# Two-batch network: decayed attention, sampled attention, experts, cross attention, quantised feed-forward

A Trainium2 kernel in raw Bass, and a series of changes to it. Each change is traced through the code, then its result is given.

The kernel runs two batches of 512 tokens through several layers with one hand-written instruction stream per engine, ordered against each other only by semaphores. TensorE projects and multiplies into eight PSUM banks, ScalarE and VectorE evacuate them, and Pool computes the reciprocal deviations of the norms and the bf16 splits in `kvS`. The first layer multiplies scores by `decay` into `aT`; the second turns predicted offsets into one-hot matrices and gathers keys and values in a loop of `SAMPLES` steps, with batch 1's `prepare` steps and batch 0's `settle` steps placed beside it. Two large spaces, `shared` and `scratch`, are carved several times, so that buffers of later phases lie on the words of earlier ones. In this kernel such reuse is safe only where a semaphore chain puts the last read before the next write.

## The inputs

The reference program's inputs, by name, type and shape:

~~~text
x: float32 [2, 512, 128]
ctx_1024: float32 [2, 77, 128]
mask_BxS2_if0: int32 [2, 77]
L0_attn_Wk: float32 [128, 128]
L0_attn_bk: float32 [128]
L0_attn_Wv: float32 [128, 128]
L0_attn_bv: float32 [128]
L0_attn_Wq: float32 [128, 128]
L0_attn_bq: float32 [128]
L0_attn_Wo: float32 [128, 128]
L0_attn_bo: float32 [128]
L0_xattn_Wk: float32 [128, 128]
L0_xattn_bk: float32 [128]
L0_xattn_Wv: float32 [128, 128]
L0_xattn_bv: float32 [128]
L0_xattn_Wq: float32 [128, 128]
L0_xattn_bq: float32 [128]
L0_xattn_Woff: float32 [80, 128]
L0_xattn_boff: float32 [80]
L0_xattn_Wo: float32 [128, 128]
L0_xattn_bo: float32 [128]
L0_ffn_gate_W: float32 [8, 128]
L0_ffn_w1_e: float32 [8, 128, 512]
L0_ffn_w3_e: float32 [8, 128, 512]
L0_ffn_w2_e: float32 [8, 512, 128]
L0_ffn_w1_s: float32 [8, 128, 64]
L0_ffn_w3_s: float32 [8, 128, 64]
L0_ffn_w2_s: float32 [8, 64, 128]
L1_attn_context: float32 [2, 256, 128]
L1_attn_Wqkvu: float32 [512, 128]
L1_attn_bqkvu: float32 [512]
L1_attn_Wout: float32 [128, 128]
L1_attn_bout: float32 [128]
L1_attn_theta: float32 [16, 1, 8]
L1_attn_ln_w: float32 [128]
L1_attn_ln_b: float32 [128]
L1_xattn_Wq: float32 [128, 128]
L1_xattn_bq: float32 [128]
L1_xattn_Aq: float32 [16, 128]
L1_xattn_Bq: float32 [128, 16]
L1_xattn_Wf: float32 [256, 128]
L1_xattn_bf: float32 [256]
L1_xattn_Af: float32 [16, 128]
L1_xattn_Bf: float32 [256, 16]
L1_xattn_Wp: float32 [128, 128]
L1_xattn_bp: float32 [128]
L1_xattn_Ap: float32 [16, 128]
L1_xattn_Bp: float32 [128, 16]
L1_ffn_w_gate: float32 [352, 128]
L1_ffn_w_up: float32 [352, 128]
L1_ffn_w_down: float32 [128, 352]
~~~

## The kernel

This version passes the check below. Parts that the changes do not touch are left out, as marked.

~~~python
import math
from contextlib import ExitStack
import numpy as np
import concourse.bass as bass
from concourse import mybir
F32 = mybir.dt.float32
BF16 = mybir.dt.bfloat16
I32 = mybir.dt.int32
F32R = mybir.dt.float32r
ALU = mybir.AluOpType
ACT = mybir.ActivationFunctionType
AX = mybir.AxisListType.X
P = 128
B, S, D = 2, 512, 128
NT = S // P
C = 77
H, HD = 16, 8
NK = 5
NO = H * NK
GO = NO // 2
CP = C + 1
E, F = 8, 512
FC = F // P
NE = E + 1
R = 16
RING = H + 4
FI = 352
QB = 16
DECAY, LR = 0.99, 0.01
EPS = 1e-5
ISQ = 1.0 / math.sqrt(HD)
A_COLS = dict(wk=0, wq=128, wv=256, wo=384, bk=512, bq=513, bv=514, n=515)
X_COLS = dict(wq=0, wkv=128, woff=384, wo=464, gate=592, bq=600, ctx=601, n=601 + B * C)
L_COLS = dict(wq=0, wkvu=128, wout=512, bq=640, theta=641, n=642)
E_COLS = dict(wq=0, wf=128, wp=384, bq=512, bk=513, n=514)
LORA_COLS = dict(aq=0, bq=128, af=256, bf=384, ap=640, bp=768, n=896)
ROWS = dict(xkv=0, abo=256, xq=384, xoff=512, xbo=592, lkvu=720, lout=1104, ev=1232, ep=1360, n=1488)
WQ_N = 6 * P + FI
TWO_PI = 2.0 * math.pi
PI_A = 6.28125
PI_B = float(np.float32(1.9353071795e-3) // 2.0 ** -21 * 2.0 ** -21)
PI_C = TWO_PI - PI_A - PI_B
PI_MAX = float(np.nextafter(np.float32(math.pi), np.float32(0)))
ROUND = 1.5 * 2.0 ** 23
HIGH_BITS = -4096
HALF_DOWN = 0.375 * 2.0 ** -23
def program(nc, d, out):
    with ExitStack() as ctx:
        def sb(name, shape, dt=F32):
            return ctx.enter_context(nc.sbuf_tensor(name, shape, dt))
        def sem(name):
            return ctx.enter_context(nc.semaphore(name))
        psum = ctx.enter_context(nc.psum_tensor("psum", [P, 8, 512], F32))
# ... lines 54 to 98 left out
        sinTok = sb("sinTok", [P, NT, D])
        ew = sb("ew", [P, 4 * D])
        ve = sb("ve", [C, B, H, HD + 1])
        peak = sb("peak", [P, 2, 4])
        total = sb("total", [P, 2, H])
        qamax = sb("qamax", [P, 3, WQ_N // QB])
        def carver(name, words):
            space = sb(name, [P, words])
            def carve(at, shape, dt=F32):
                n = int(np.prod(shape[1:]))
                size = n if dt != BF16 else (n + 1) // 2
                assert at + size <= words, (name, at + size)
                ap = space[0:shape[0], at:at + size]
                if dt != F32:
                    ap = ap.bitcast(dt)
                if len(shape) > 2:
                    names = [f"d{i}" for i in range(len(shape) - 1)]
                    ap = ap.rearrange(f"p ({' '.join(names)}) -> p {' '.join(names)}",
                                      **{k: v for k, v in zip(names[1:], shape[2:])})
                return ap, at + size
            return carve
        shared = carver("shared", 18016)
        aT, at = shared(0, [P, B, NT, S])
        vO, at = shared(at, [P, B, S])
        qT, at = shared(at, [P, B, S])
        decay, at = shared(at, [P, S])
        wa, at = shared(at, [P, A_COLS["n"]])
        lora, after_a = shared(at, [R, LORA_COLS["n"]])
        vSam, at = shared(0, [P, RING, NT, NK * 2 * HD])
        where, at = shared(at, [P, 4, NT, NO])
        whereI, at = shared(at, [P, NT, NO], I32)
        w01, at = shared(at, [P, B, H, NT, NK, 2])
        qTok, at = shared(at, [P, B, NT, D])
        digitsT, at = shared(at, [3 * GO + 2, B, 2, S], BF16)
        before_sel = at = max(at, after_a)
        sel, at = shared(at, [3 * GO + 2, GO, CP], BF16)
        kvF, at = shared(at, [CP, H, 2, 2, HD])
        kvR, at = shared(at, [CP, H, 2, 2, HD])
        kvS, at = shared(at, [CP, B, 3, H, 2, 2 * HD], BF16)
        oneHot, at = shared(at, [CP, 2, NK, S], BF16)
        rows, at = shared(at - 2560, [2, ROWS["n"]])
        selF, at = shared(at, [2 * E, E, P])
        lnw, at = shared(before_sel + 1560, [P, D])
        lnb, at = shared(at, [P, D])
        blockMask, at = shared(at, [P, P])
        causal, at = shared(at, [P, 4 * C])
        keT, at = shared(at, [P, B, C])
        xGate, _ = shared(before_sel, [P, 2, S])
        wguT, at = shared(before_sel + 1560 + 1024, [P, 6 * P])
        wdT, at = shared(at, [P, 3, D])
        gSilu, at = shared(before_sel + 1560 + 1024 + 1536, [P, 2, S])
        hidden, at = shared(at, [P, 2, S])
        qSilu, at = shared(0, [P, S])
        qCos, at = shared(at, [P, S])
        qSin, at = shared(at, [P, S])
        kSilu, at = shared(at, [P, NT, D])
        kCos, at = shared(at, [P, NT, D])
        kSin, at = shared(at, [P, NT, D])
        vTok, at = shared(at, [P, NT, D])
        uTok, at = shared(at, [P, NT, D])
        state, at = shared(at, [P, 2, D])
        kBlock, at = shared(at, [P, H, C])
        qe, at = shared(at, [P, S])
        prob, at = shared(at, [P, 3, 4, C])
        probT, at = shared(at, [C, 2, 4 * P])
        xq, at = shared(at, [P, NT, D])
        hq, at = shared(at, [P, 2, FI])
        hqT, at = shared(at, [P, 2, 3, P])
        assert at <= before_sel
        scratch = carver("scratch", 3 * WQ_N)
        qtW, _ = scratch(0, [P, 3, WQ_N])
        qt, at = scratch(0, [P, 3, S])
        sg, at = scratch(at, [P, 2, FI])
        hf, at = scratch(at, [P, 2, FI])
        digits, at = scratch(0, [P, NT * 2, P], BF16)
        beats, _ = scratch(0, [P, 2, NT, E * E])
        prod, at = scratch(at, [P, NT, NK * 2, HD])
        scores, at = scratch(at, [P, H, NT, NK * 2])
        small, at = scratch(at, [P, 4, H * NT, NK])
        tiny, at = scratch(at, [P, 3, NT * H])
        angle, turns = yT[:, 0, :], uTok.rearrange("p t k -> p (t k)")
        rowHigh, at = scratch(0, [2, ROWS["n"] - ROWS["abo"]])
        shares = sb("shares", [P, H * NT, NK, 2])
        def sems(names):
            return [sem(n) for n in names.split()]
        (ld_x, ld_attn, ld_decay, ld_const, ld_rows, ld_x0, ld_mask, ld_sel, ld_moe, ld_angle, ld_rot, ld_cross,
         ld_quant, stored) = sems("ld_x ld_attn ld_decay ld_const ld_rows ld_x0 ld_mask ld_sel ld_moe ld_angle "
                                  "ld_rot ld_cross ld_quant stored")
        dve_step, act_step, pool_step = sems("dve_step act_step pool_step")
        set_ready = sem("set_ready")
        ld_sele, m_sele = sems("ld_sele m_sele")
        rows_split = sem("rows_split")
        ln_moments, ln_rstd, ln_xn, ln_turned, ln_xT = (
            sems(f"ln_{name}0 ln_{name}1") for name in "moments rstd xn turned xT".split())
        a_fold, a_folded, a_proj, a_kq, a_v, a_scores, a_decayed, a_y = sems(
            "a_fold a_folded a_proj a_kq a_v a_scores a_decayed a_y")
        (x_sel, x_ctx, x_kv, x_kvf, x_kvs, x_q, x_qT, x_off, x_offread, x_qt, x_qtok, x_digits, x_turn, x_digT, x_dist,
         x_hotA, x_hotD, x_sampled, x_kread, x_vread, x_max, x_exp, x_shares, x_shared, x_ctxt, x_yturn, x_yT, x_y,
         x_done) = sems("x_sel x_ctx x_kv x_kvf x_kvs x_q x_qT x_off x_offread x_qt x_qtok x_digits x_turn x_digT "
                        "x_dist x_hotA x_hotD x_sampled x_kread x_vread x_max x_exp x_shares x_shared x_ctxt x_yturn "
                        "x_yT x_y x_done")
        (m_logits, m_sub, m_exp, m_gates, m_gturn, m_gT, m_bcast, m_xg, m_g, m_u, m_silu, m_h, m_out, m_accS,
         m_turn) = sems("m_logits m_sub m_exp m_gates m_gturn m_gT m_bcast m_xg m_g m_u m_silu m_h m_out m_accS m_turn")
        (l_angle, l_cs, l_csturn, l_cstok, l_q, l_qs, l_qrot, l_kvu, l_kvuread, l_kcos, l_ksin, l_state, l_masked,
         l_out, l_mom, l_rstd, l_z, l_zturn, l_zT, l_y) = sems(
            "l_angle l_cs l_csturn l_cstok l_q l_qs l_qrot l_kvu l_kvuread l_kcos l_ksin l_state l_masked l_out l_mom "
            "l_rstd l_z l_zturn l_zT l_y")
        (e_lora, e_weights, e_kv, e_kve, e_kb, e_q, e_qe, e_s, e_sub, e_exp, e_pt, e_pts, e_yh, e_ytok,
# ... lines 207 to 213 left out
        PREPARE, SETTLE, READY, TAIL = 11, 22, 18, 77
        CHUNKS = NE * FC
        EARLY, LATE = 38, 29
# ... lines 217 to 220 left out
        S_BANKS = ((4, 5), (0, 1, 2))
        PT_BANKS = ((6,), (3, 4))
        Y_BANKS = ((7,), (5, 6))
        GU_BANKS = (((4, 5),), ((0, 1), (2, 3)))
        HT_BANKS = ((6,), (4, 5))
        DOWN_BANKS = ((7,), (6, 7))
        XT_BANK = (7, 4)
        G_BANKS = ((1, 2), (1,))
        U_BANKS = ((4, 5), (2,))
        SPREAD_BANK = (6, 3)
# ... lines 231 to 236 left out
        Q_BANK, OFF_BANK, QTOK_BANK = (0, 3), (2, 3), (1, 3)
        ON_DVE = ((1, 4), (1,))
        def by_dve(i):
            return i % NK in ON_DVE[i // (NK * H)]
        SAMPLES, LAG = B * H * NK, 3
        ROTATIONS = (9, 10, 12, 14, 15, 16, 18, 20, 22)
        def beside_samples(i, prepare, settle):
            b, j = divmod(i, H * NK)
            if b == 0 and j % NK == NK - 1 and j // NK < PREPARE:
                prepare(1, j // NK)
            if b == 1 and j >= 4 and (j - 4) % 3 == 0 and (j - 4) // 3 < SETTLE:
                settle(0, (j - 4) // 3)
# ... lines 249 to 264 left out
        def _(sp):
            sp.dma_start(x[:, 0:NT, :], d["x"][:, 0:NT, :]).then_inc(ld_x, 16)
            sp.dma_start(x[:, NT:, :], d["x"][:, NT:, :]).then_inc(ld_x, 16)
            sp.dma_start(ident[:], d["ident"]).then_inc(ld_const, 16)
            sp.dma_start(wa[:], d["wa"]).then_inc(ld_attn, 16)
            sp.dma_start(rows[:], d["rows"]).then_inc(ld_rows, 16)
            sp.dma_start(selF[:], d["selE"]).then_inc(ld_sele, 16)
# ... lines 272 to 275 left out
            sp.dma_start(factor[:], d["factor"]).then_inc(ld_sel, 16)
            sp.dma_start(decay[:], d["decay"]).then_inc(ld_decay, 16)
            sp.dma_start(wl[:], d["wl"]).then_inc(ld_angle, 16)
            sp.dma_start(cosT[:], d["position"]).then_inc(ld_angle, 16)
# ... lines 280 to 282 left out
            sp.dma_start(we[:], d["we"]).then_inc(ld_cross, 16)
            sp.dma_start(lora[:], d["lora"]).then_inc(ld_cross, 16)
            sp.dma_start(headMask[:], d["headMask"]).then_inc(ld_cross, 16)
            sp.dma_start(lower[:], d["lower"]).then_inc(ld_moe, 16)
# ... lines 287 to 304 left out
        def _(pool):
            steps = [0]
            def link(ins):
                steps[0] += 1
                ins.then_inc(pool_step, 1)
                pool.wait_ge(pool_step, steps[0])
            def rstd_of(ready, n, b, done):
                pool.wait_ge(ready, n)
                link(pool.tensor_scalar(varEps[:, b, :], moments[:, b, :, 1], EPS, None, ALU.add))
                pool.tensor_tensor(rstd[:, b, :], varEps[:, b, :], minusHalf[:], ALU.pow).then_inc(done, 1)
            def norm(layer, b):
                rstd_of(ln_moments[b], layer + 1, b, ln_rstd[b])
            pool.memset(wquant[:, 5 * P:6 * P], 0.0).then_inc(set_ready, 1)
            link(pool.memset(minusHalf[:], -0.5))
            link(pool.memset(ve[:], 1.0))
            pool.memset(ones[:], 1.0).then_inc(set_ready, 1)
            link(pool.memset(ctxP[:], 0.0))
            for b in range(B):
                norm(0, b)
            pool.wait_ge(ld_x0, 32)
            pool.tensor_copy(ctxP[:, :, 1:C + 1],
                             wx[:, X_COLS["ctx"]:].rearrange("p (b c) -> p b c", b=B)).then_inc(x_ctx, 1)
            pool.wait_ge(ld_sel, 32)
            pool.wait_ge(ld_const, 16)
            rows_sel = 3 * GO + 2
            pool.tensor_tensor(sel[:], pick[:].unsqueeze(2).to_broadcast([rows_sel, GO, CP]),
                               factor[:].unsqueeze(1).to_broadcast([rows_sel, GO, CP]), ALU.mult).then_inc(x_sel, 1)
            pool.tensor_copy(identB[:], ident[:]).then_inc(x_sel, 1)
            pool.wait_ge(ld_sele, 16)
            pool.tensor_copy(selE[:], selF[:]).then_inc(m_sele, 1)
            for b in range(B):
                pool.wait_ge(x_kvf, b + 1)
                src = kvF[:].rearrange("p h v j e -> p h v (j e)")
                rest = kvR[:].rearrange("p h v j e -> p h v (j e)")
                link(pool.tensor_copy(kvS[:, b, 0], src))
                link(pool.tensor_tensor(rest, src, kvS[:, b, 0], ALU.subtract))
                link(pool.tensor_copy(kvS[:, b, 1], rest))
                pool.tensor_tensor(kvS[:, b, 2], rest, kvS[:, b, 1], ALU.subtract).then_inc(x_kvs, 1)
                pool.wait_ge(x_kvs, b + 1)
            for b in range(B):
                norm(1, b)
            def settle(b, k):
                if 3 <= k <= 6:
                    q = k - 3
                    pool.wait_ge(x_shares, b + 1)
                    pool.wait_ge(x_vread, b * H + 4 * q + 4)
                    v3 = vSam[:, (b * H + 4 * q) % RING:(b * H + 4 * q) % RING + 4].rearrange(
                        "p h t (s e) -> p (h t s) e", e=HD)
                    w = shares[:, 4 * q * NT:4 * (q + 1) * NT].rearrange("p a k j -> p (a k j)")
                    pool.tensor_tensor(v3, v3, w.unsqueeze(2).to_broadcast([P, 4 * NT * NK * 2, HD]),
                                       ALU.mult).then_inc(x_shared, 1)
                elif k == 12:
                    norm(2, b)
            def tail(b, k):
                if k in (3, 24, 57):
                    norm({3: 3, 24: 4, 57: 5}[k], b)
                elif k == 11:
                    pool.wait_ge(l_kvuread, NT * (b + 1))
                    pool.wait_ge(l_cstok, 2)
                    pool.tensor_tensor(kSin[:], kSilu[:], sinTok[:], ALU.mult).then_inc(l_ksin, 1)
                elif k == 17:
                    rstd_of(l_mom, b + 1, b, l_rstd)
                elif k == 19:
                    pool.wait_ge(e_kve, 2)
                    if b:
                        pool.wait_ge(e_s, b * H)
# ... lines 371 to 382 left out
        def _(act):
# ... lines 384 to 388 left out
            def keys_queries(b):
                act.wait_ge(a_proj, 3 * b + 2)
                evacuate(kT[:, b, :], bank[4 * b], bias=wa[:, A_COLS["bk"]:A_COLS["bk"] + 1]).then_inc(a_kq, 1)
                evacuate(qT[:, b, :], bank[4 * b + 1], bias=wa[:, A_COLS["bq"]:A_COLS["bq"] + 1]).then_inc(a_kq, 1)
            act.wait_ge(a_fold, 1)
            evacuate(wvo[:], bank[0][:, 0:D]).then_inc(a_folded, 1)
# ... lines 395 to 410 left out
            keys_queries(1)
            def prepare(b, k):
                if k == 1:
                    norm_evac(1, b)
                elif k == 3:
                    act.wait_ge(x_q, b + 1)
                    evacuate(kT[:, b, :], bank[Q_BANK[b]],
                             bias=wx[:, X_COLS["bq"]:X_COLS["bq"] + 1]).then_inc(x_qT, 1)
                elif k == 7:
                    act.wait_ge(x_qt, b + 1)
                    act.mul(qTok[:, b].rearrange("p t k -> p (t k)"), bank[QTOK_BANK[b]], ISQ).then_inc(x_qtok, 1)
                elif k == 10:
                    act.wait_ge(x_turn, b + 1)
                    turned = bank[3][0:3 * GO + 2, :].bitcast(BF16).rearrange("p (t g k) -> p g t k", t=NT, g=2)
                    act.copy(digitsT[:, b].rearrange("p g (t k) -> p g t k", t=NT), turned).then_inc(x_digT, 1)
            def one_hot(i):
                n = i // NK
                if n >= 2:
                    act.wait_ge(x_sampled, n - 1)
                act.wait_ge(x_dist, i + 1)
                act.activation(oneHot[:, n % 2, i % NK, :], bank[i % 3][0:CP, :], ACT.Relu,
                               bias=1.0, scale=-1.0).then_inc(x_hotA, 1)
# ... lines 433 to 437 left out
            def settle(b, k):
                if k == 1:
                    act.wait_ge(x_max, b + 1)
                    act.activation(small[:, 2], small[:, 1], ACT.Exp).then_inc(x_exp, 1)
                elif k == 9:
                    act.wait_ge(x_yturn, b + 1)
                    evacuate(yT[:, b, :], bank[3]).then_inc(x_yT, 1)
                elif k == 15:
                    norm_evac(2, b)
                elif k == 18:
                    act.wait_ge(m_sub, b + 1)
                    act.activation(probs[:, 1], probs[:, 0], ACT.Exp).then_inc(m_exp, 1)
                elif k == 21:
                    act.wait_ge(m_gturn, b + 1)
                    evacuate(gatesT[b][:], bank[3][0:2 * E, :]).then_inc(m_gT, 1)
# ... lines 453 to 548 left out
            def kvu(b, t):
# ... lines 550 to 553 left out
                evacuate(uTok[:, t, :], src[:, 2 * D:3 * D]).then_inc(l_kvuread, 1)
            for k in range(PREPARE):
                prepare(0, k)
            for i in range(SAMPLES):
                if not by_dve(i):
                    one_hot(i)
                if i % NK == 3 and i > NK:
                    read_values(i // NK - 1)
                beside_samples(i, prepare, settle)
            read_values(B * H - 1)
            for i in range(CHUNKS):
# ... lines 565 to 575 left out
        def _(dve):
            steps = [0]
            def link(ins):
                steps[0] += 1
                ins.then_inc(dve_step, 1)
                dve.wait_ge(dve_step, steps[0])
# ... lines 582 to 588 left out
            def norm_stats(b):
                moments_of(lambda t: x[:, b * NT + t, :], b, ln_moments[b])
            def norm_apply(layer, b):
                dve.wait_ge(ln_rstd[b], layer + 1)
                for t in range(NT):
                    ins = dve.tensor_scalar(xn[:, b * NT + t, :], x[:, b * NT + t, :], moments[:, b, t, 0:1],
                                            rstd[:, b, t:t + 1], ALU.subtract, ALU.mult)
                ins.then_inc(ln_xn[b], 1)
                dve.wait_ge(ln_xn[b], layer + 1)
# ... lines 598 to 605 left out
            def quantise(src, dst, n, tmp, ops, done):
# ... lines 607 to 613 left out
                for o in ops:
                    if o == 0:
                        link(dve.tensor_reduce(amax, cut(src), AX, ALU.max, apply_absolute_value=True))
                    elif o == 1:
                        link(dve.tensor_scalar(scale, amax, 1.0 / 6.0, 1e-12, ALU.mult, ALU.max))
                    elif o == 2:
                        link(dve.reciprocal(inv, scale))
# ... lines 621 to 625 left out
                    elif o == 5:
                        link(dve.tensor_scalar(step, step, 1.0, ROUND / 2, ALU.max, ALU.mult))
                    elif o == 6:
                        link(dve.scalar_tensor_tensor(y, xs, -HALF_DOWN, xs, ALU.mult, ALU.add))
# ... lines 630 to 635 left out
            for b in range(B):
                dve.wait_ge(ld_x, 32)
                norm_stats(b)
                norm_apply(0, b)
            dve.wait_ge(ld_rows, 32)
            split = rows[:, ROWS["abo"]:]
# ... lines 642 to 646 left out
            link(dve.tensor_reduce(lens[:, 0, :], maskF[:], AX, ALU.add))
            link(dve.tensor_scalar(lens[:, 0, :], lens[:, 0, :], -1.0, float(C - 1), ALU.mult, ALU.add))
            link(dve.tensor_scalar(lens[:, 1, :], lens[:, 0, :], 0.0, 2.0, ALU.is_ge, ALU.mult))
            link(dve.tensor_scalar(lens[:, 1, :], lens[:, 1, :], -1.0, None, ALU.add))
            link(dve.tensor_tensor(lens[:, 2, :], lens[:, 0, :], lens[:, 1, :], ALU.mult))
            link(dve.tensor_scalar(lens[:, 3, :], lens[:, 2, :], -1.0, None, ALU.mult))
            link(dve.reciprocal(lens[:, 4, :], lens[:, 2, :]))
            def decayed(b):
                dve.wait_ge(a_proj, 3 * b + 3)
                dve.tensor_copy(vO[:, b, :], bank[4 * b + 2]).then_inc(a_v, 1)
                dve.wait_ge(ld_decay, 16)
                for i in range(NT):
                    dve.wait_ge(a_scores, NT * b + i + 1)
                    w = S - P * i
                    dve.tensor_tensor(aT[:, b, i, 0:w], bank[4 * b + (0, 1, 3, 2)[i]][:, 0:w], decay[:, 0:w],
                                      ALU.mult).then_inc(a_decayed, 1)
            def attended(b):
                dve.wait_ge(a_y, b + 1)
                residual(b, bank[4 * b])
                norm_stats(b)
            decayed(0)
            link(dve.memset(digits[:, :, 3 * GO:P], 1.0))
            attended(0)
            norm_apply(1, 0)
            decayed(1)
            attended(1)
            norm_apply(1, 1)
            def prepare(b, k):
                sign, size, minus, inv = (lens[:, i, b:b + 1] for i in (1, 2, 3, 4))
                a, q, r, m = (where[:, i] for i in range(4))
                wi = whereI[:]
                if k == 5:
                    dve.wait_ge(x_off, b + 1)
                    dve.tensor_tensor(a, bank[OFF_BANK[b]][:, 0:NT * NO].rearrange("p (t k) -> p t k", t=NT),
                                      refOff[:].unsqueeze(1).to_broadcast([P, NT, NO]), ALU.add).then_inc(x_offread, 1)
                    dve.wait_ge(x_offread, b + 1)
                    link(dve.tensor_tensor(a, a, loc[:].unsqueeze(2).to_broadcast([P, NT, NO]), ALU.add))
                    link(dve.tensor_scalar(a, a, sign, None, ALU.mult))
                    link(dve.tensor_scalar(q, a, inv, None, ALU.mult))
                    link(dve.tensor_copy(wi, q))
                    link(dve.tensor_copy(r, wi))
                elif k == 6:
                    link(dve.tensor_tensor(m, r, q, ALU.is_gt))
                    link(dve.tensor_tensor(q, r, m, ALU.subtract))
                    link(dve.scalar_tensor_tensor(r, q, minus, a, ALU.mult, ALU.add))
                    link(dve.tensor_scalar(m, r, 0.0, size, ALU.is_lt, ALU.mult))
                    link(dve.tensor_tensor(r, r, m, ALU.add))
                    link(dve.tensor_scalar(m, r, size, minus, ALU.is_ge, ALU.mult))
                    link(dve.tensor_tensor(r, r, m, ALU.add))
                elif k == 7:
                    link(dve.tensor_scalar(r, r, sign, None, ALU.mult))
                    link(dve.tensor_scalar(a, r, float(C) / (C - 1), 0.5, ALU.mult, ALU.add))
                    link(dve.tensor_copy(wi, a))
                    link(dve.tensor_copy(r, wi))
                    link(dve.tensor_tensor(m, r, a, ALU.is_gt))
                    link(dve.tensor_tensor(r, r, m, ALU.subtract))
                elif k == 8:
                    n8 = r.rearrange("p t (g k) -> p (t g) k", g=2)
                    m8 = m.rearrange("p t (g k) -> p (t g) k", g=2)
                    link(dve.tensor_copy(digits[:, :, 0:GO], n8))
                    link(dve.tensor_tensor(m8, n8, n8, ALU.mult))
                    link(dve.tensor_copy(digits[:, :, GO:2 * GO], m8))
                    dve.tensor_tensor(digits[:, :, 2 * GO:3 * GO], m8, digits[:, :, GO:2 * GO],
                                      ALU.subtract).then_inc(x_digits, 1)
                elif k == 9:
                    f1 = w01[:, b, :, :, :, 1].rearrange("p h t k -> p t h k")
                    f0 = w01[:, b, :, :, :, 0].rearrange("p h t k -> p t h k")
                    link(dve.tensor_tensor(f1, a.rearrange("p t (h k) -> p t h k", k=NK),
                                           r.rearrange("p t (h k) -> p t h k", k=NK), ALU.subtract))
                    link(dve.tensor_scalar(f0, f1, -1.0, 1.0, ALU.mult, ALU.add))
            def one_hot(i):
                n = i // NK
                if n >= 2:
                    dve.wait_ge(x_sampled, n - 1)
                dve.wait_ge(x_dist, i + 1)
                dve.tensor_scalar(oneHot[:, n % 2, i % NK, :], bank[i % 3][0:CP, :], 0.0, None,
                                  ALU.is_equal).then_inc(x_hotD, 1)
            def dots(n):
# ... lines 725 to 730 left out
                dve.wait_ge(x_kread, n + 1)
                link(dve.tensor_reduce(scores[:, h], prod[:], AX, ALU.add))
            def sum_values(b, q):
                dve.wait_ge(x_shared, 4 * b + q + 1)
# ... lines 735 to 737 left out
            def settle(b, k):
                flat = [small[:, i] for i in range(4)]
                wide = [P, NT * H, NK]
                sc = scores[:].rearrange("p h t (k j) -> p (h t k) j", j=2)
                w = w01[:, b].rearrange("p h t k j -> p (h t k) j")
                if k == 0:
                    link(dve.tensor_tensor(sc, sc, w, ALU.mult))
                    link(dve.tensor_tensor(flat[0].rearrange("p a k -> p (a k)"), sc[:, :, 0], sc[:, :, 1], ALU.add))
                    link(dve.tensor_reduce(tiny[:, 0, :], flat[0], AX, ALU.max))
                    dve.tensor_tensor(flat[1], flat[0], tiny[:, 0, :].unsqueeze(2).to_broadcast(wide),
                                      ALU.subtract).then_inc(x_max, 1)
# ... lines 749 to 762 left out
                elif k == 13:
                    norm_apply(2, b)
                elif k == 17:
                    dve.wait_ge(ld_moe, 64)
                    dve.wait_ge(m_logits, b + 1)
                    lg = bank[3][:, 0:NT * E].rearrange("p (t e) -> p t e", t=NT)
                    link(dve.tensor_reduce(rstat[:, 0, :], lg, AX, ALU.max))
                    dve.tensor_tensor(probs[:, 0], lg, rstat[:, 0, :].unsqueeze(2).to_broadcast([P, NT, E]),
                                      ALU.subtract).then_inc(m_sub, 1)
# ... lines 772 to 791 left out
            def angles(k):
# ... lines 793 to 802 left out
                else:
                    link(dve.scalar_tensor_tensor(dst[:], turns, -PI_B, dst[:], ALU.mult, ALU.add))
                    link(dve.scalar_tensor_tensor(dst[:], turns, -PI_C, dst[:], ALU.mult, ALU.add))
                    link(dve.tensor_scalar(dst[:], dst[:], quarter * TWO_PI, PI_MAX, ALU.add, ALU.min))
                    dve.tensor_scalar(dst[:], dst[:], -PI_MAX, None, ALU.max).then_inc(l_angle, 1)
            def rotations(k):
                if k < 5:
                    angles(k)
# ... lines 811 to 844 left out
            def tail(b, k):
# ... lines 846 to 850 left out
                elif k in (4, 25, 58):
                    norm_apply({4: 3, 25: 4, 58: 5}[k], b)
                elif k == 10:
                    dve.wait_ge(l_qs, b + 1)
# ... lines 855 to 916 left out
            def soften(b, j):
                n = b * H + j
                s3 = bank[S_BANKS[b][j % len(S_BANKS[b])]][:, 0:4 * C].rearrange("p (h c) -> p h c", h=4)
                dve.wait_ge(e_s, n + 1)
                link(dve.tensor_reduce(peak[:, n % 2, :], s3, AX, ALU.max))
                if n >= 3:
                    dve.wait_ge(e_pt, n - 2)
                dve.tensor_tensor(prob[:, n % 3], s3, peak[:, n % 2, :].unsqueeze(2).to_broadcast([P, 4, C]),
                                  ALU.subtract).then_inc(e_sub, 1)
            def normalise(b, t):
                tot = total[:, t % 2, :]
                y = bank[Y_BANKS[b][t % len(Y_BANKS[b])]][:, 0:H * (HD + 1)].rearrange("p (h e) -> p h e", e=HD + 1)
                dve.wait_ge(e_yh, b * H + 4 * t + 4)
                link(dve.reciprocal(tot, y[:, :, HD]))
                dve.tensor_tensor(yTok[:, b, t, :].rearrange("p (h e) -> p h e", e=HD), y[:, :, 0:HD],
                                  tot.unsqueeze(2).to_broadcast([P, H, HD]), ALU.mult).then_inc(e_ytok, 1)
                dve.wait_ge(e_ytok, b * NT + t + 1)
            def quantise_hidden(b, t, ops):
                u = b * NT + t
                if u >= 2:
                    dve.wait_ge(f_hturn, u - 1)
                quantise(hf[:, u % 2, :], hq[:, u % 2, :], FI, qt, ops, f_hq)
            def finish(b, t):
                u = b * NT + t
                dve.wait_ge(f_y, u + 1)
                dve.tensor_tensor(x[:, u, :], x[:, u, :], bank[DOWN_BANKS[b][t % len(DOWN_BANKS[b])]][:, 0:D],
                                  ALU.add).then_inc(f_done, 1)
            prepare(0, 5)
            dve.wait_ge(ld_cross, 48)
            dve.wait_ge(e_lora, 1)
            dve.scalar_tensor_tensor(ew[:], bank[7], 1.0 / 16.0, we[:, 0:4 * D], ALU.mult,
                                     ALU.add).then_inc(e_weights, 1)
            for k in range(6, PREPARE):
                prepare(0, k)
            for i in range(SAMPLES):
                if by_dve(i):
                    one_hot(i)
                if i % NK == 2 and i > NK:
                    dots(i // NK - 1)
                beside_samples(i, prepare, settle)
            dots(B * H - 1)
            for i in range(CHUNKS):
                hidden_chunk(0, i)
                beside_experts(i, settle, ready, rotations)
            for i in range(CHUNKS):
                hidden_chunk(1, i)
                for k in early_steps(i):
                    tail(0, k)
            for k in range(TAIL):
                for j in late_steps(k):
                    tail(0, j)
                tail(1, k)
        @block.tensor
        def _(pe):
            def mm(o, lhsT, rhs, start=True, stop=True):
                return pe.matmul(o, lhsT, rhs, start=start, stop=stop)
            def with_bias(o, lhsT, rhs, bias):
                mm(o, lhsT, rhs, True, False)
                return mm(o, ones[:, 0:o.shape[0]].bitcast(F32R), bias, False, True)
            def turn_norm(layer, b):
                pe.wait_ge(ln_xn[b], layer + 1)
                for t in range(NT):
                    ins = pe.transpose(bank[turn_bank(layer, b)][:, t * P:t * P + P], xn[:, b * NT + t, :], ident[:])
                ins.then_inc(ln_turned[b], 1)
# ... lines 981 to 988 left out
            pe.wait_ge(ld_attn, 16)
            mm(bank[0][:, 0:D], wa[:, A_COLS["wv"]:A_COLS["wv"] + D], wa[:, A_COLS["wo"]:A_COLS["wo"] + D])
            mm(bank[0][0:1, D:2 * D], wa[:, A_COLS["bv"]:A_COLS["bv"] + 1],
               wa[:, A_COLS["wo"]:A_COLS["wo"] + D]).then_inc(a_fold, 1)
            pe.wait_ge(ld_const, 16)
            pe.wait_ge(ld_rows, 32)
# ... lines 995 to 997 left out
            def project(b):
                xb = xT[:, b, :]
                pe.wait_ge(ln_xT[b], 1)
                mm(bank[4 * b], wa[:, 0:D], xb).then_inc(a_proj, 1)
                if b:
                    pe.wait_ge(x_kvf, B)
                mm(bank[4 * b + 1], wa[:, A_COLS["wq"]:A_COLS["wq"] + D], xb).then_inc(a_proj, 1)
                for t in range(NT):
                    o = bank[4 * b + 2][:, t * D:t * D + D]
                    mm(o, xT[:, b, t * P:t * P + P], wvo[:], True, False)
                    ins = mm(o, ones[0:1, :], bvo[:], False, True)
                ins.then_inc(a_proj, 1)
            def context(b):
# ... lines 1011 to 1014 left out
                ins.then_inc(x_kv, 1)
            def scores(b):
                pe.wait_ge(a_kq, 2 * b + 2)
                pe.wait_ge(a_v, b + 1)
                for i in range(NT):
                    mm(bank[4 * b + (0, 1, 3, 2)[i]][:, 0:S - P * i], kT[:, b, P * i:P * i + P],
                       qT[:, b, P * i:]).then_inc(a_scores, 1)
            def attend(b):
                pe.wait_ge(a_decayed, NT * (b + 1))
                for t in range(NT):
                    o = bank[4 * b][:, t * D:t * D + D]
                    for i in range(t + 1):
                        mm(o, aT[:, b, i, (t - i) * P:(t - i) * P + P], vO[:, b, i * D:i * D + D], i == 0, False)
                    ins = mm(o, ones[:].bitcast(F32R), row("abo", D), False, True)
                ins.then_inc(a_y, 1)
            pe.wait_ge(a_folded, 2)
            project(0)
            pe.wait_ge(x_ctx, 1)
            pe.wait_ge(ld_x0, 32)
            context(0)
            scores(0)
            context(1)
            pe.wait_ge(rows_split, 1)
            attend(0)
            project(1)
            scores(1)
            def prepare(b, k):
                if k == 0:
                    turn_norm(1, b)
                elif k == 2:
                    pe.wait_ge(ln_xT[b], 2)
                    mm(bank[Q_BANK[b]], wx[:, 0:D], xT[:, b, :]).then_inc(x_q, 1)
                elif k == 4:
                    pe.wait_ge(x_qT, b + 1)
                    for t in range(NT):
                        ins = with_bias(bank[OFF_BANK[b]][:, t * NO:t * NO + NO], kT[:, b, t * P:t * P + P],
                                        wx[:, X_COLS["woff"]:X_COLS["woff"] + NO], row("xoff", NO))
                    ins.then_inc(x_off, 1)
                elif k == 6:
                    pe.wait_ge(x_offread, b + 1)
                    for t in range(NT):
                        ins = with_bias(bank[QTOK_BANK[b]][:, t * D:t * D + D], xT[:, b, t * P:t * P + P],
                                        wx[:, 0:D], row("xq", D))
                    ins.then_inc(x_qt, 1)
                elif k == 9:
                    pe.wait_ge(x_digits, b + 1)
                    pe.wait_ge(x_qtok, b + 1)
                    turned = bank[3][0:3 * GO + 2, :].bitcast(BF16)
                    for t in range(2 * NT):
                        ins = pe.transpose(turned[:, t * P:t * P + P], digits[:, t, 0:3 * GO + 2], identB[:])
                    ins.then_inc(x_turn, 1)
# ... lines 1066 to 1089 left out
            def settle(b, k):
                if k == 8:
                    pe.wait_ge(x_ctxt, 4 * (b + 1))
                    turn_tiles(bank[3], yTok[:, b], x_yturn)
                elif k == 10:
                    pe.wait_ge(x_yT, b + 1)
                    out_proj(bank[3], b, wx[:, X_COLS["wo"]:X_COLS["wo"] + D], row("xbo", D), x_y)
                elif k == 14:
                    turn_norm(2, b)
                elif k == 16:
                    pe.wait_ge(ln_xT[b], 3)
                    for t in range(NT):
                        ins = mm(bank[3][:, t * E:t * E + E], xT[:, b, t * P:t * P + P],
                                 wx[:, X_COLS["gate"]:X_COLS["gate"] + E])
                    ins.then_inc(m_logits, 1)
                elif k == 20:
                    pe.wait_ge(m_gates, b + 1)
                    for t in range(NT):
                        ins = pe.transpose(bank[3][0:2 * E, t * P:t * P + P],
                                           gateParts[:, t].rearrange("p i e -> p (i e)"), ident[:])
                    ins.then_inc(m_gturn, 1)
# ... lines 1111 to 1276 left out
                    pe.wait_ge(f_h, u + 1 - len(GU_BANKS[b]))
                mm(bank[gb][:, 0:FI], xT[:, b, t * P:t * P + P], wguT[:, 0:FI])
                mm(bank[ub][:, 0:FI], xT[:, b, t * P:t * P + P], wguT[:, FI:2 * FI]).then_inc(f_gu, 1)
            def turn_hidden(b, t):
                u = b * NT + t
                hb = HT_BANKS[b]
                pe.wait_ge(f_hq, u + 1)
                if t >= len(hb):
                    pe.wait_ge(f_hT, u + 1 - len(hb))
                for c in range(3):
                    n = P if c < 2 else FI - 2 * P
                    ins = pe.transpose(bank[hb[t % len(hb)]][0:n, c * P:c * P + P], hq[:, u % 2, c * P:c * P + n],
                                       ident[:])
                ins.then_inc(f_hturn, 1)
            def down(b, t):
                u = b * NT + t
                db = DOWN_BANKS[b]
                pe.wait_ge(f_hT, u + 1)
                if t >= len(db):
                    pe.wait_ge(f_done, u + 1 - len(db))
                for c in range(3):
                    n = P if c < 2 else FI - 2 * P
                    ins = mm(bank[db[t % len(db)]][:, 0:D], hqT[0:n, u % 2, c, :], wdT[0:n, c, :], c == 0, c == 2)
                ins.then_inc(f_y, 1)
            prepare(0, 0)
            attend(1)
            prepare(0, 2)
            pe.wait_ge(ld_cross, 48)
            for a0, b0, o, n in (("aq", "bq", 0, D), ("af", "bf", D, 2 * D), ("ap", "bp", 3 * D, D)):
                ins = mm(bank[7][:, o:o + n], lora[:, LORA_COLS[a0]:LORA_COLS[a0] + D],
                         lora[:, LORA_COLS[b0]:LORA_COLS[b0] + n])
            ins.then_inc(e_lora, 1)
            prepare(0, 4)
            for k in range(5, PREPARE):
                prepare(0, k)
            pe.wait_ge(x_sel, 2)
            pe.wait_ge(x_kvs, B)
            pe.wait_ge(x_digT, 1)
            pe.wait_ge(e_weights, 1)
            pe.wait_ge(m_sele, 1)
            pe.wait_ge(rows_split, 1)
            for i in range(SAMPLES):
                if i >= LAG:
                    made(i - LAG)
                distances(i)
                if i >= LAG:
                    gather(i - LAG)
                beside_samples(i, prepare, settle)
            for i in range(SAMPLES - LAG, SAMPLES):
                made(i)
                gather(i)
            pe.wait_ge(ld_moe, 64)
            for b in range(B):
                pe.wait_ge(m_gT, b + 1)
                if b == 0:
                    pe.wait_ge(x_vread, B * H)
                spread_gate(b, 0)
                for i in range(CHUNKS):
                    expert_in(b, i)
                    if i:
                        expert_out(b, i - 1)
# ... lines 1338 to 1347 left out
def _layout(inputs):
# ... lines 1349 to 1355 left out
    t["x"] = g["x"].reshape(B * NT, P, D).transpose(1, 0, 2)
    t["wa"] = np.concatenate([g["L0_attn_Wk"].T, g["L0_attn_Wq"].T, g["L0_attn_Wv"], g["L0_attn_Wo"].T,
                              col(g["L0_attn_bk"]), col(g["L0_attn_bq"]), col(g["L0_attn_bv"])], 1)
    t["wx"] = np.concatenate([g["L0_xattn_Wq"].T, g["L0_xattn_Wk"].T, g["L0_xattn_Wv"].T, g["L0_xattn_Woff"].T,
# ... lines 1360 to 1362 left out
    t["we"] = np.concatenate([g["L1_xattn_Wq"].T, g["L1_xattn_Wf"].T, g["L1_xattn_Wp"].T, col(g["L1_xattn_bq"]),
                              col(bf[0:D])], 1)
    t["lora"] = np.concatenate([g["L1_xattn_Aq"], g["L1_xattn_Bq"].T, g["L1_xattn_Af"], g["L1_xattn_Bf"].T,
                                g["L1_xattn_Ap"], g["L1_xattn_Bp"].T], 1)
    t["rows"] = np.concatenate([g["L0_xattn_bk"], g["L0_xattn_bv"], g["L0_attn_bo"], g["L0_xattn_bq"],
# ... lines 1368 to 1380 left out
    lag = np.arange(S)[None, :] - p[:, None]
    t["decay"] = np.where(lag > 0, LR * DECAY ** np.maximum(lag - 1.0, 0.0), 0.0).astype(f32)
    m = np.arange(CP)
    pick = np.zeros((3 * GO + 2, GO), f32)
    pick[:3 * GO] = np.tile(np.eye(GO), (3, 1))
# ... lines 1386 to 1390 left out
    t["selE"] = np.ascontiguousarray(np.broadcast_to(np.tile(np.eye(E, dtype=f32), (2, 1))[:, :, None], (2 * E, E, P)))
# ... lines 1392 to 1394 left out
    t["causal"] = np.tile(np.where(p[:, None] >= np.arange(C)[None, :], 0.0, -2.0 ** 100), (1, 4)).astype(f32)
    t["lower"] = rep((np.arange(E)[None, :] < np.arange(E)[:, None]).astype(f32))
    t["refOff"] = rep(np.tile(np.arange(-NK // 2, NK + -NK // 2), H).astype(f32))
# ... lines 1398 to 1403 left out
def kernel(**inputs):
# ... lines 1405 to 1408 left out
    for name, a in _layout(inputs).items():
        arrays[f"in_{name}"] = a
        aps[name] = nc.dram_tensor(f"in_{name}", a.shape, mybir.dt.from_np(a.dtype), kind="ExternalInput").ap()
    out = nc.dram_tensor("out", (P, B * NT, D), F32, kind="ExternalOutput").ap()
# ... lines 1413 to 1416 left out
~~~

## The check

Each version is built for the chip and then run in the instruction-level simulator with its race detector on. The run must end, and the outputs must be finite and agree with the reference within bounds. A version can fail by a data race (a PSUM bank conflict among them), a semaphore race, a deadlock, NaN or inf, wrong values, a read of memory that it has not written, or a refusal by the build. The simulator fills memory that was never written with NaN and refuses most reads of bytes that still belong to an earlier tile.

## Change 1, to the kernel above

~~~diff
--- before.py
+++ after.py
@@ -178,6 +178,9 @@
         tiny, at = scratch(at, [P, 3, NT * H])
         angle, turns = yT[:, 0, :], uTok.rearrange("p t k -> p (t k)")
         rowHigh, at = scratch(0, [2, ROWS["n"] - ROWS["abo"]])
+        decay, at = scratch(at, [P, S])
+        wa, at = scratch(at, [P, A_COLS["n"]])
+        lora, at = scratch(at, [R, LORA_COLS["n"]])
         shares = sb("shares", [P, H * NT, NK, 2])
         def sems(names):
             return [sem(n) for n in names.split()]
@@ -341,8 +344,9 @@
                 link(pool.tensor_copy(kvS[:, b, 1], rest))
                 pool.tensor_tensor(kvS[:, b, 2], rest, kvS[:, b, 1], ALU.subtract).then_inc(x_kvs, 1)
                 pool.wait_ge(x_kvs, b + 1)
-            for b in range(B):
-                norm(1, b)
+                if b == 0:
+                    norm(1, 0)
+            norm(1, 1)
             def settle(b, k):
                 if 3 <= k <= 6:
                     q = k - 3
@@ -669,8 +673,6 @@
             attended(0)
             norm_apply(1, 0)
             decayed(1)
-            attended(1)
-            norm_apply(1, 1)
             def prepare(b, k):
                 sign, size, minus, inv = (lens[:, i, b:b + 1] for i in (1, 2, 3, 4))
                 a, q, r, m = (where[:, i] for i in range(4))
@@ -946,8 +948,11 @@
             dve.wait_ge(e_lora, 1)
             dve.scalar_tensor_tensor(ew[:], bank[7], 1.0 / 16.0, we[:, 0:4 * D], ALU.mult,
                                      ALU.add).then_inc(e_weights, 1)
-            for k in range(6, PREPARE):
+            for k in range(6, 9):
                 prepare(0, k)
+            attended(1)
+            prepare(0, 9)
+            norm_apply(1, 1)
             for i in range(SAMPLES):
                 if by_dve(i):
                     one_hot(i)
@@ -1037,7 +1042,6 @@
             pe.wait_ge(rows_split, 1)
             attend(0)
             project(1)
-            scores(1)
             def prepare(b, k):
                 if k == 0:
                     turn_norm(1, b)
@@ -1299,16 +1303,18 @@
                     ins = mm(bank[db[t % len(db)]][:, 0:D], hqT[0:n, u % 2, c, :], wdT[0:n, c, :], c == 0, c == 2)
                 ins.then_inc(f_y, 1)
             prepare(0, 0)
+            scores(1)
+            prepare(0, 2)
+            prepare(0, 4)
             attend(1)
-            prepare(0, 2)
             pe.wait_ge(ld_cross, 48)
             for a0, b0, o, n in (("aq", "bq", 0, D), ("af", "bf", D, 2 * D), ("ap", "bp", 3 * D, D)):
                 ins = mm(bank[7][:, o:o + n], lora[:, LORA_COLS[a0]:LORA_COLS[a0] + D],
                          lora[:, LORA_COLS[b0]:LORA_COLS[b0] + n])
             ins.then_inc(e_lora, 1)
-            prepare(0, 4)
             for k in range(5, PREPARE):
                 prepare(0, k)
+            pe.wait_ge(ln_moments[1], 2)
             pe.wait_ge(x_sel, 2)
             pe.wait_ge(x_kvs, B)
             pe.wait_ge(x_digT, 1)
~~~

The change carves `decay`, `wa` and `lora` a second time from `scratch`, and moves batch 1's `scores`, `attend`, `attended` and `norm_apply` among batch 0's `prepare` steps, with matching waits and Pool norms. Two things are to be checked: whether every wait in the new order has its increment reachable, and whether `decay`, `wa` and `lora` are last read before `scores`, `small` and `tiny` overwrite them.

TensorE now runs `prepare(0, 0)`, `scores(1)`, `prepare(0, 2)`, `prepare(0, 4)`, `attend(1)`, then the `lora` matmuls. `scores(1)` needs `a_kq` 4 and `a_v` 2, which `keys_queries(1)` and the copy in `decayed(1)` give after `project(1)`. Eight `a_decayed` counts release `attend(1)`, and `prepare(0, 4)` raises `x_off` for VectorE's `prepare(0, 5)`. `attended(1)` needs nothing behind TensorE's new wait, so `ln_moments[1]` reaches 2, and Pool's `norm(1, 1)` releases `norm_apply(1, 1)`. The same wait holds the sampling loop's matmuls until `attended(1)`, which reads bank 4 and now follows `e_weights`, has raised that count.

The later binding wins, so `decay`, `wa` and `lora` occupy scratch words 1232–3154. `scores` (832–1471), `small` (1472–2751) and `tiny` (2752–2943) are first written in the sampling loop. Before it VectorE waits for `e_lora` 1 and `a_y` 2. The second lies behind `a_decayed` 8, `a_kq` 4 and `project(1)`, because matmuls complete in program order (the Trainium skill, "TensorE: Matmul & The Clock Gate"). ScalarE writes `small[:, 2]` only after `x_max`.

`where`, now written earlier, starts at shared word 6400, past `aT`, `vO` and `qT`, which end at 6144.

Verdict: it passes the check.

Result: the version passed the check.

## Change 2, to the kernel above

~~~diff
--- before.py
+++ after.py
@@ -1306,9 +1306,9 @@
                 ins = mm(bank[7][:, o:o + n], lora[:, LORA_COLS[a0]:LORA_COLS[a0] + D],
                          lora[:, LORA_COLS[b0]:LORA_COLS[b0] + n])
             ins.then_inc(e_lora, 1)
-            prepare(0, 4)
             for k in range(5, PREPARE):
                 prepare(0, k)
+            pe.wait_ge(ln_moments[1], 2)
             pe.wait_ge(x_sel, 2)
             pe.wait_ge(x_kvs, B)
             pe.wait_ge(x_digT, 1)
~~~

The change removes the TensorE call `prepare(0, 4)` that follows the `lora` matmuls and adds a wait for `ln_moments[1]` to reach 2 before the sampling loop. Two things are to be checked: whether `ln_moments[1]` reaches 2 without needing work that TensorE issues after that wait, and whether `x_off` still reaches the count that `prepare(0, 5)` on VectorE waits for.

`ln_moments[1]` gets its first count from the opening `norm_stats` loop and its second from `attended(1)`. On VectorE that call stands before `prepare(0, 5)`, and its `a_y` 2 comes from `attend(1)`, which TensorE issues before `prepare(0, 2)`. The new wait needs nothing that TensorE issues behind it.

`x_off` is raised by one printed line, `ins.then_inc(x_off, 1)` in TensorE's `prepare` at k equal to 4. With the call deleted, `range(5, PREPARE)` covers steps 5 to 10, and the remaining step 4 is `prepare(1, 4)`, called by `beside_samples` at i = 24 of the sampling loop. VectorE's `prepare(0, 5)` waits for `x_off` 1 while the count is 0.

TensorE meanwhile enters `prepare(0, 6)` and waits for `x_offread` 1. The line that raises `x_offread` is the `tensor_tensor` behind VectorE's `x_off` wait. TensorE therefore never reaches the sampling loop, nor the new wait before it, and `x_off` stays 0. ScalarE stops too, in `prepare(0, 7)`, because `x_qt` follows TensorE's `x_offread` wait. The kernel deadlocks.

Verdict: it deadlocks.

Result: the version deadlocked.

~~~text
DeadlockException: Deadlock detected!
simulate(): machine quiescent with 45 timeline(s) still parked — deadlock:
  core 0 I-1314: parked on SemWait { wait: SyncWait { sync_type: semaphore, id: 146, ant_name: Some("x_off"), wait_mode: sem_ge_imm, wait_value: Some(1), wait_reg: None }, receive_overhead_ns: 7 }
  core 0 I-1316: parked on DeviceAcquire { device: Engine { engine: DVE, component: WAIT_STAGE }, role: OTHER, parts: DeviceParts { mask: 65535, mode: 0 } }
  core 0 I-1318: parked on DeviceAcquire { device: Engine { engine: DVE, component: WAIT_STAGE }, role: OTHER, parts: DeviceParts { mask: 65535, mode: 0 } }
  core 0 I-1320: parked on DeviceAcquire { device: Engine { engine: DVE, component: WAIT_STAGE }, role: OTHER, parts: DeviceParts { mask: 65535, mode: 0 } }
[cut]
~~~

## Change 3, on top of change 1

~~~diff
--- before.py
+++ after.py
@@ -121,16 +121,13 @@
         aT, at = shared(0, [P, B, NT, S])
         vO, at = shared(at, [P, B, S])
         qT, at = shared(at, [P, B, S])
-        decay, at = shared(at, [P, S])
-        wa, at = shared(at, [P, A_COLS["n"]])
-        lora, after_a = shared(at, [R, LORA_COLS["n"]])
         vSam, at = shared(0, [P, RING, NT, NK * 2 * HD])
         where, at = shared(at, [P, 4, NT, NO])
         whereI, at = shared(at, [P, NT, NO], I32)
         w01, at = shared(at, [P, B, H, NT, NK, 2])
         qTok, at = shared(at, [P, B, NT, D])
         digitsT, at = shared(at, [3 * GO + 2, B, 2, S], BF16)
-        before_sel = at = max(at, after_a)
+        before_sel = at
         sel, at = shared(at, [3 * GO + 2, GO, CP], BF16)
         kvF, at = shared(at, [CP, H, 2, 2, HD])
         kvR, at = shared(at, [CP, H, 2, 2, HD])
@@ -344,9 +341,8 @@
                 link(pool.tensor_copy(kvS[:, b, 1], rest))
                 pool.tensor_tensor(kvS[:, b, 2], rest, kvS[:, b, 1], ALU.subtract).then_inc(x_kvs, 1)
                 pool.wait_ge(x_kvs, b + 1)
-                if b == 0:
-                    norm(1, 0)
-            norm(1, 1)
+            for b in range(B):
+                norm(1, b)
             def settle(b, k):
                 if 3 <= k <= 6:
                     q = k - 3
~~~

The change drops the `shared` carvings of `decay`, `wa` and `lora`, sets `before_sel` from `digitsT` alone, and issues both Pool `norm(1, b)` calls after the `kvS` loop. Two things are to be checked: whether `x_kvf` reaches 2 without depending on the `ln_rstd[0]` increment of `norm(1, 0)`, and whether buffers placed from `before_sel` stay clear of live `shared` data.

Pool waits for `x_kvf` 2 in the loop's second trip, ahead of `norm(1, 0)`. TensorE issues `context(0)` and `context(1)` before `project(1)`, and `project(1)` itself holds `pe.wait_ge(x_kvf, B)`. The second count of `ln_rstd[0]` is awaited by `norm_apply(1, 0)` on VectorE, whose result `ln_xn[0]` 2 is awaited by `turn_norm(1, 0)`, behind that wait. After `norm_apply(1, 0)` VectorE runs `decayed(1)`, which waits for `a_proj` 6, also given behind it. `attend(0)` waits for `a_decayed` 4, which `decayed(0)` gives. The dependence thus runs from `x_kvf` 2 to `norm(1, 0)` and onwards, with no edge back.

`qT` ends at shared word 6144, and the next carving restarts at 0, so the three deleted lines shift nothing. `vSam` ends at 6400, `where` at 7680, `whereI` at 8000, `w01` at 9280, `qTok` at 10304 and `digitsT` at 11328. The deleted `after_a` was 6144 + 512 + 515 + 896 = 8067, so the old `max` also gave 11328. `sel` and everything placed from `before_sel` keep their words, past the end of `digitsT`.

Verdict: it passes the check.

Result: the version passed the check.

## Change 4, to the kernel above

~~~diff
--- before.py
+++ after.py
@@ -1037,7 +1037,6 @@
             pe.wait_ge(rows_split, 1)
             attend(0)
             project(1)
-            scores(1)
             def prepare(b, k):
                 if k == 0:
                     turn_norm(1, b)
~~~

The change removes the TensorE call `scores(1)` that follows `project(1)`, leaving the other calls in place. Two things are to be checked: whether `a_scores` still reaches every count that `decayed(1)` waits for, and whether `aT[:, 1]` holds batch 1's decayed scores, with `a_decayed` at its full count, when `attend(1)` reads it.

`a_scores` is raised by the matmuls of TensorE's `scores(b)`, once for each of `NT` = 4 blocks. With the call deleted, `scores(0)` is the one call left, so the count stands at 4. On VectorE `decayed(1)` passes `a_proj` 6, copies `vO[:, 1, :]`, passes `ld_decay`, and then waits for `NT * b + i + 1`, which is 5 at its first block. No instruction issued so far brings the fifth count.

`aT[:, 1]` is written by the `tensor_tensor` behind that wait, which also raises `a_decayed`. `decayed(0)` left `a_decayed` at 4. TensorE finishes `project(1)` and `prepare(0, 0)`, the latter released by `norm_apply(1, 0)`, and then `attend(1)` waits for `NT * (b + 1)` = 8. It never reads the unwritten half.

VectorE is now held for a score that TensorE does not issue, and TensorE is held for VectorE's products. Pool stops in `norm(1, 1)`, because `ln_moments[1]` gets its second count in `attended(1)`, and ScalarE stops for `x_q`, which `prepare(0, 2)` raises after `attend(1)`. The kernel deadlocks.

Verdict: it deadlocks.

Result: the version deadlocked.

~~~text
DeadlockException: Deadlock detected!
simulate(): machine quiescent with 67 timeline(s) still parked — deadlock:
  core 0 I-1288: parked on SemWait { wait: SyncWait { sync_type: semaphore, id: 136, ant_name: Some("a_scores"), wait_mode: sem_ge_imm, wait_value: Some(5), wait_reg: None }, receive_overhead_ns: 7 }
  core 0 I-1290: parked on DeviceAcquire { device: Engine { engine: DVE, component: WAIT_STAGE }, role: OTHER, parts: DeviceParts { mask: 65535, mode: 0 } }
  core 0 I-1292: parked on DeviceAcquire { device: Engine { engine: DVE, component: WAIT_STAGE }, role: OTHER, parts: DeviceParts { mask: 65535, mode: 0 } }
  core 0 I-1294: parked on DeviceAcquire { device: Engine { engine: DVE, component: WAIT_STAGE }, role: OTHER, parts: DeviceParts { mask: 65535, mode: 0 } }
[cut]
~~~
